# A change to a kernel

A Trainium2 kernel in raw Bass. Each change is traced through the code before it is run; then its result is given, and at the end why.

## The inputs

From the reference program:

~~~python
kernel_name = 'mk_cond_resid_d4_seqx_r4_f9c2e6'
~~~

The reference program's inputs, by name, type and shape:

~~~text
x: float32 [2, 1024, 256]
cond_64: float32 [2, 64]
fside_16xSxS_0: float32 [16, 1024, 1024]
mask_BxS_bf1: bool [2, 1024]
mask_BxS_bk0: bool [2, 1024]
L0_cond_wt: float32 [8, 256]
L0_cond_wg: float32 [8, 64]
L0_cond_w_gate: float32 [8, 256, 128]
L0_cond_w_up: float32 [8, 256, 128]
L0_cond_w_down: float32 [8, 128, 256]
L0_cond_sw_gate: float32 [256, 256]
L0_cond_sw_up: float32 [256, 256]
L0_cond_sw_down: float32 [256, 256]
L1_cond_g_norm: float32 [256]
L1_cond_Wq: float32 [256, 1024]
L1_cond_Wkv: float32 [256, 128]
L1_cond_q_scale: float32 [64]
L1_cond_k_scale: float32 [64]
L1_cond_null_attn_bias: float32 [16]
L1_cond_w0: float32 [1, 256]
L1_cond_b0: float32 [256]
L1_cond_g0: float32 [256]
L1_cond_w1: float32 [256, 256]
L1_cond_b1: float32 [256]
L1_cond_g1: float32 [256]
L1_cond_w2: float32 [256, 16]
L1_cond_b2: float32 [16]
L1_cond_Wout: float32 [1024, 256]
L1_cond_g_out: float32 [256]
L2_cond_g_in: float32 [256]
L2_cond_null_attn_bias: float32 [16]
L2_cond_Wq: float32 [256, 1024]
L2_cond_Wkv: float32 [256, 128]
L2_cond_Wo: float32 [1024, 256]
L2_cond_g_out: float32 [256]
L3_cond_g_norm: float32 [256]
L3_cond_Wq: float32 [256, 1024]
L3_cond_Wkv: float32 [256, 128]
L3_cond_q_scale: float32 [64]
L3_cond_k_scale: float32 [64]
L3_cond_null_attn_bias: float32 [16]
L3_cond_w0: float32 [1, 256]
L3_cond_b0: float32 [256]
L3_cond_g0: float32 [256]
L3_cond_w1: float32 [256, 256]
L3_cond_b1: float32 [256]
L3_cond_g1: float32 [256]
L3_cond_w2: float32 [256, 16]
L3_cond_b2: float32 [16]
L3_cond_Wout: float32 [1024, 256]
L3_cond_g_out: float32 [256]
~~~

## The kernel

This version passes the check below. Parts that the changes do not touch are left out, as marked.

~~~python
from contextlib import ExitStack, contextmanager
from itertools import count
import numpy as np
import concourse.bass as bass
from concourse import mybir
F32 = mybir.dt.float32
FR = mybir.dt.float32r
U8 = mybir.dt.uint8
U32 = mybir.dt.uint32
ALU = mybir.AluOpType
ACT = mybir.ActivationFunctionType
AX = mybir.AxisListType
P = 128
B, S, D = 2, 1024, 256
NT = S // P
NTT = B * NT
KD = D // P
H, DH = 16, 64
# ... lines 19 to 22 left out
BANK = 512
# ... lines 24 to 41 left out
    def __init__(self, eng, sem, start=0):
        self.eng, self.sem, self.start, self.n = eng, sem, start, 0
    def step(self, instruction):
        instruction.then_inc(self.sem, 1)
        self.n += 1
    def settle(self):
        self.eng.wait_ge(self.sem, self.start + self.n)
# ... lines 49 to 53 left out
def start(eng, sems, marks, *names):
    for name in names:
        eng.sem_inc(sems[name], marks[name])
# ... lines 57 to 60 left out
        def sb(name, shape, dt=F32):
            return stack.enter_context(nc.sbuf_tensor(f"{name}_{serial}", shape, dt))
# ... lines 63 to 67 left out
def f32(ap):
    return ap.bitcast(F32)
# ... lines 70 to 74 left out
def moe_route(nc, t, x, wt_t, cond_t, wg_t):
    names = ["x_in", "w_in", "x_tr", "x_hi", "x_lo", "w_hl", "logits", "dve", "exp_in", "exp_out"]
    with tensors(nc) as (sb, ps):
# ... lines 78 to 92 left out
        tr = [ps(f"route_tr{n}", [P, KD * P]) for n in range(2)]
        lp = ps("route_lp", [P, NTT, E])
        with Phase(nc, t, names) as (block, s):
# ... lines 96 to 108 left out
            def _(eng):
                eng.wait_ge(s["w_in"], 80)
                eng.wait_ge(s["x_in"], 64)
                for n in range(NTT):
                    if n >= 2:
                        eng.wait_ge(s["x_lo"], n - 1)
                    for k in range(KD):
                        last = eng.transpose(tr[n % 2][:, k * P:(k + 1) * P],
# ... lines 117 to 127 left out
            def _(eng):
                for n in range(NTT):
                    eng.wait_ge(s["x_tr"], n + 1)
                    eng.activation(t["xt_h"][:, :, n * P:(n + 1) * P],
                                   tr[n % 2][:].rearrange("p (k i) -> p k i", k=KD), ACT.Copy).then_inc(s["x_hi"], 1)
# ... lines 133 to 135 left out
            def _(eng):
# ... lines 137 to 141 left out
                own.step(eng.tensor_tensor(wt_l[:], wt[:], f32(wt_h[:]), ALU.subtract))
                eng.tensor_copy(cond_b[:], cond[:].unsqueeze(2).to_broadcast([G, B, P])).then_inc(s["w_hl"], 1)
                for n in range(NTT):
                    eng.wait_ge(s["x_hi"], n + 1)
                    eng.tensor_tensor(t["xt_l"][:, :, n * P:(n + 1) * P],
                                      tr[n % 2][:].rearrange("p (k i) -> p k i", k=KD),
                                      f32(t["xt_h"][:, :, n * P:(n + 1) * P]), ALU.subtract).then_inc(s["x_lo"], 1)
                eng.wait_ge(s["logits"], 1)
                own.step(eng.tensor_scalar(logits[:], lp[:], 0.5, None, ALU.mult))
# ... lines 151 to 156 left out
                eng.tensor_tensor(shifted[:], logits[:], top[:, :, 0:1].to_broadcast([P, NTT, E]),
                                  ALU.subtract).then_inc(s["exp_in"], 1)
# ... lines 159 to 161 left out
                iota = t["iota"][:].unsqueeze(1).to_broadcast([P, NTT, E])
                own.step(eng.tensor_tensor(chosen[:], iota, top_f[:, :, 0:1].to_broadcast([P, NTT, E]), ALU.is_equal))
                own.step(eng.tensor_tensor(other[:], iota, top_f[:, :, 1:2].to_broadcast([P, NTT, E]), ALU.is_equal))
                own.settle()
                own.step(eng.tensor_tensor(chosen[:], chosen[:], other[:], ALU.add))
                eng.wait_ge(s["exp_out"], 1)
                def normalize(eps):
                    own.step(eng.tensor_reduce(total[:], score[:], AX.X, ALU.add))
                    own.settle()
                    if eps:
                        own.step(eng.tensor_scalar(total[:], total[:], eps, None, ALU.add))
# ... lines 173 to 176 left out
                own.step(eng.tensor_tensor(score[:], score[:], inv[:].unsqueeze(2).to_broadcast([P, NTT, E]), ALU.mult))
                own.settle()
                own.step(eng.tensor_tensor(score[:], score[:], chosen[:], ALU.mult))
# ... lines 180 to 183 left out
                own.step(eng.tensor_tensor(t["expert_w"][:, 0:E, :].rearrange("p e n -> p n e"), score[:],
                                           inv[:].unsqueeze(2).to_broadcast([P, NTT, E]), ALU.mult))
                own.settle()
def moe_experts(nc, t, w_gate, w_up, w_down):
# ... lines 188 to 193 left out
    with tensors(nc) as (sb, ps):
# ... lines 195 to 209 left out
        with Phase(nc, t, names) as (block, s):
# ... lines 211 to 258 left out
            def _(eng):
                start(eng, s, marks, "slope", "hid_hi")
                with eng.Fori(0, NU // PAR) as it:
                    turn = Turns(s, it, marks)
                    def slope_of(c):
                        turn.wait(eng, "gu", c + 1)
                        turn.wait(eng, "hidden", c - 1)
                        eng.activation(slope[:, c % 2, :], gate[c % 2][:], ACT.Copy, scale=0.01).then_inc(s["slope"], 1)
                    slope_of(0)
                    for c in range(TURN):
# ... lines 269 to 272 left out
                        eng.activation(hid_h[:, c % 2, :], hid[:, c % 2, :], ACT.Copy).then_inc(s["hid_hi"], 1)
            @block.gpsimd
            def _(eng):
                start(eng, s, marks, "hid_lo")
                with eng.Fori(0, NU // PAR) as it:
                    turn = Turns(s, it, marks)
                    for c in range(TURN):
                        turn.wait(eng, "hid_hi", c + 1)
                        eng.tensor_tensor(hid_l[:, c % 2, :], hid[:, c % 2, :], f32(hid_h[:, c % 2, :]),
                                          ALU.subtract).then_inc(s["hid_lo"], 1)
            @block.vector
            def _(eng):
                start(eng, s, marks, "w_split", "hidden", "added")
                with eng.Fori(0, NU // PAR) as it:
                    turn = Turns(s, it, marks)
                    own = Own(eng, s["dve"], it * marks["dve"])
                    def split(q):
# ... lines 290 to 295 left out
                        eng.tensor_tensor(wl[:, q, :], raw[:, q, :], f32(wh[:, q, :]), ALU.subtract
                                          ).then_inc(s["w_split"], 1)
                    def add_down(c):
# ... lines 299 to 301 left out
                        for i in range(TPC):
                            n = (c % NC) * TPC + i
                            last = eng.scalar_tensor_tensor(t["x"][:, n, :], down[c % 2][:, i, :], unit_w[:, q, n:n + 1],
                                                            t["x"][:, n, :], ALU.mult, ALU.add)
                        last.then_inc(s["added"], 1)
                    split(0)
                    for c in range(TURN):
# ... lines 309 to 316 left out
                        eng.tensor_tensor(hid[:, c % 2, :], leaky[:, c % 2, :], up[c % 2][:], ALU.mult
# ... lines 318 to 321 left out
def relative_bias(nc, t, w):
    names = ["in", "dve", "act_in", "act_out", "tr", "tr_free", "tr_hi", "mm", "pool_in", "pool_out", "out"]
    NS = 2
    with tensors(nc) as (sb, ps):
# ... lines 326 to 338 left out
        tr = [ps(f"rb_tr{n}", [P, KD * P]) for n in range(2)]
        mm = ps("rb_mm", [P, NT, D])
        with Phase(nc, t, names) as (block, s):
# ... lines 342 to 357 left out
            def _(eng):
# ... lines 359 to 366 left out
                for full, hi, lo in ((w1, w1h, w1l), (w2, w2h, w2l)):
                    own.step(eng.tensor_tensor(lo[:], full[:], f32(hi[:]), ALU.subtract))
                for n in range(NT):
                    own.step(eng.scalar_tensor_tensor(h[:, n, :], vec["w0"][:], t["dist"][:, n:n + 1], vec["b0"][:],
                                                      ALU.mult, ALU.add))
                for layer in range(NS):
                    g = vec[f"g{layer}"]
                    if layer:
                        eng.wait_ge(s["mm"], 1)
                        own.step(eng.tensor_tensor(h[:], mm[:], vec["b1"][:].unsqueeze(1).to_broadcast([P, NT, D]),
                                                   ALU.add))
# ... lines 378 to 384 left out
                    eng.tensor_scalar(rstd[:], mv[:, :, 1], EPS, None, ALU.add).then_inc(s["act_in"], 1)
# ... lines 386 to 388 left out
                    for n in range(NT):
                        own.step(eng.tensor_scalar(h[:, n, :], h[:, n, :], mv[:, n, 0:1], rstd[:, n:n + 1],
                                                   ALU.subtract, ALU.mult))
                    own.settle()
                    eng.tensor_tensor(h[:], h[:], g[:].unsqueeze(1).to_broadcast([P, NT, D]), ALU.mult
                                      ).then_inc(s["act_in"], 1)
                    eng.wait_ge(s["act_out"], 2 * layer + 2)
                    own.step(eng.tensor_scalar(e[:], e[:], 1.0, None, ALU.add))
# ... lines 397 to 399 left out
                    eng.tensor_tensor(h[:], h[:], e[:], ALU.mult).then_inc(s["pool_out"], 1)
                    for n in range(NT):
                        eng.wait_ge(s["tr_hi"], NT * layer + n + 1)
                        eng.tensor_tensor(htl[:, :, n * P:(n + 1) * P], tr[n % 2][:].rearrange("p (k i) -> p k i", k=KD),
                                          f32(hth[:, :, n * P:(n + 1) * P]), ALU.subtract).then_inc(s["tr_free"], 1)
                eng.wait_ge(s["mm"], 2)
                eng.tensor_scalar(brow[:, 0:S], mm[0:H, 0:S // D, :].rearrange("p a b -> p (a b)"), b2[:], None, ALU.add
                                  ).then_inc(s["out"], 1)
            @block.scalar
            def _(eng):
                for layer in range(NS):
                    eng.wait_ge(s["act_in"], 2 * layer + 1)
                    eng.activation(rstd[:], rstd[:], ACT.Sqrt).then_inc(s["act_out"], 1)
                    eng.wait_ge(s["act_in"], 2 * layer + 2)
                    eng.activation(e[:], h[:], ACT.Exp, scale=-1.0).then_inc(s["act_out"], 1)
                    for n in range(NT):
                        if layer and n == 0:
                            eng.wait_ge(s["mm"], 1)
                        eng.wait_ge(s["tr"], NT * layer + n + 1)
                        eng.activation(hth[:, :, n * P:(n + 1) * P], tr[n % 2][:].rearrange("p (k i) -> p k i", k=KD),
                                       ACT.Copy).then_inc(s["tr_hi"], 1)
            @block.tensor
            def _(eng):
                for layer in range(NS):
                    eng.wait_ge(s["pool_out"], layer + 1)
                    for n in range(NT):
                        if NT * layer + n >= 2:
                            eng.wait_ge(s["tr_free"], NT * layer + n - 1)
                        for k in range(KD):
                            last = eng.transpose(tr[n % 2][:, k * P:(k + 1) * P], h[:, n, k * P:(k + 1) * P],
                                                 t["ident"][:])
                        last.then_inc(s["tr"], 1)
# ... lines 432 to 445 left out
def layer_weights(nc, t, w, cond, normed):
    names = ["in", "dve", "act", "fold", "null_mm", "pool"]
    with tensors(nc) as (sb, ps):
# ... lines 449 to 455 left out
        qs = sb("lw_qs", [P, DH])
        ss = sb("lw_ss", [P, 1])
        v0 = sb("lw_v0", [P, 1])
        v0m = sb("lw_v0m", [P, NPAIR * H])
        vps = ps("lw_vps", [H, D])
        n_in = 16 * (9 + 2 * normed)
        with Phase(nc, t, names) as (block, s):
            @block.sync
            def _(eng):
                def load(dst, src):
                    eng.dma_start(dst, src).then_inc(s["in"], 16)
                load(wq[:], w["Wq"].rearrange("(k p) n -> p k n", p=P))
                load(wx[:, :, 0:2 * DH], w["Wkv"].rearrange("(k p) n -> p k n", p=P))
                load(gain[:], w["g_norm"])
                load(k0[:], rows(cond[0, :]))
                for c in range(2):
                    load(v0[c * DH:(c + 1) * DH, :], cond[1, :].rearrange("(d o) -> d o", o=1))
                if normed:
                    load(t["kscale"][:], rows(w["k_scale"]))
                    load(qs[:], rows(w["q_scale"]))
                load(t["null_bias"][:], rows(w["null_attn_bias"]))
                load(t["gain_out"][:], rows(w["g_out"]))
                load(wo[:], w["Wout"].rearrange("(a p) n -> p a n", p=P))
                eng.wait_ge(s["in"], n_in)
            @block.vector
            def _(eng):
                own = Own(eng, s["dve"])
                own.step(eng.memset(v0m[:], 0.0))
                eng.wait_ge(s["in"], n_in)
                own.settle()
                for c in range(2):
                    last = eng.tensor_copy(v0m[c * DH:(c + 1) * DH, c:c + (H + 2) * (NPAIR - 1) + 1:H + 2],
                                           v0[c * DH:(c + 1) * DH, :].to_broadcast([DH, NPAIR]))
                last.then_inc(s["fold"], 1)
                for k in range(KD):
                    own.step(eng.tensor_scalar(wq[:, k, :], wq[:, k, :], gain[:, k:k + 1], None, ALU.mult))
                    own.step(eng.tensor_scalar(wx[:, k, 0:2 * DH], wx[:, k, 0:2 * DH], gain[:, k:k + 1], None, ALU.mult))
                if normed:
                    own.step(eng.scalar_tensor_tensor(t["kscale"][:], t["kscale"][:], 8.0, qs[:], ALU.mult, ALU.mult))
                    own.step(eng.tensor_tensor(k0n[:], k0[:], k0[:], ALU.mult))
                    own.settle()
                    own.step(eng.tensor_reduce(ss[:], k0n[:], AX.X, ALU.add))
                    own.settle()
                    eng.sem_inc(s["pool"], 1)
                    eng.wait_ge(s["act"], 1)
                    own.step(eng.tensor_scalar(ss[:], ss[:], 1e-12, None, ALU.max))
                    own.settle()
                    own.step(eng.reciprocal(ss[:], ss[:]))
                    own.settle()
                    own.step(eng.scalar_tensor_tensor(k0n[:], k0[:], ss[:, 0:1], t["kscale"][:], ALU.mult, ALU.mult))
                else:
                    own.step(eng.tensor_scalar(k0n[:], k0[:], DH ** -0.5, None, ALU.mult))
                own.settle()
                for k in range(KD):
                    own.step(eng.tensor_tensor(prod[:, k, :].rearrange("p (h d) -> p h d", h=H),
                                               wq[:, k, :].rearrange("p (h d) -> p h d", h=H),
                                               k0n[:].unsqueeze(1).to_broadcast([P, H, DH]), ALU.mult))
                own.settle()
                for k in range(KD):
                    own.step(eng.tensor_reduce(wx[:, k, 2 * DH:], prod[:, k, :].rearrange("p (h d) -> p h d", h=H),
                                               AX.X, ALU.add))
                own.settle()
                for full, hi in ((wq, "wq_h"), (wx, "wx_h"), (wo, "wo_h")):
                    own.step(eng.tensor_copy(t[hi][:], full[:]))
                own.settle()
                for full, hi, lo in ((wq, "wq_h", "wq_l"), (wx, "wx_h", "wx_l"), (wo, "wo_h", "wo_l")):
                    own.step(eng.tensor_tensor(t[lo][:], full[:], f32(t[hi][:]), ALU.subtract))
                eng.wait_ge(s["null_mm"], 1)
                own.step(eng.tensor_copy(t["null_out"][:], vps[:]))
                own.settle()
            @block.scalar
            def _(eng):
                if normed:
                    eng.wait_ge(s["pool"], 1)
                    eng.activation(ss[:], ss[:], ACT.Sqrt).then_inc(s["act"], 1)
            @block.tensor
            def _(eng):
                eng.wait_ge(s["in"], n_in)
                eng.wait_ge(s["fold"], 1)
                for a in range(NPAIR):
                    last = eng.matmul(vps[:], v0m[:, a * H:(a + 1) * H], wo[:, a, :], start=a == 0, stop=a == NPAIR - 1)
                last.then_inc(s["null_mm"], 1)
def project(nc, t, b, mask, normed):
    names = ["mask_in", "dve", "var", "std", "xn", "xtr", "xt_hi", "xt_lo", "q", "kv", "q_copy", "kv_copy", "sumsq",
# ... lines 540 to 545 stand in the diff
        xb = sb("pj_xb", [P, NT, D])
        stats = sb("pj_stats", [P, NT, 6])
# ... lines 548 to 554 stand in the diff
        ss = sb("pj_ss", [P, 2, H + 1])
        kn = sb("pj_kn", [P, DH])
        nul = sb("pj_nul", [P, H])
        qhl = sb("pj_qhl", [P, 2, H, 2 * DH], FR)
        khl = sb("pj_khl", [P, 2, 2 * P], FR)
        qt = sb("pj_qt", [P, 2, H, P], FR)
        xtr = ps("pj_xtr", [P, BANK])[:, 0:KD * P]
        qps = [ps(f"pj_q{n}", [P, H * DH]) for n in range(2)]
        kvp = ps("pj_kv", [P, BANK])
        trs = [ps(f"pj_tr{n}", [P, NG * P]) for n in range(2)]
        with Phase(nc, t, names) as (block, s):
            @block.sync
            def _(eng):
                eng.dma_start(mask8[:], mask[bass.ds(b, 1), :, :].rearrange("o p t -> p (o t)")
                              ).then_inc(s["mask_in"], 16)
                for n in range(NT):
                    eng.wait_ge(s["out"], GR * (n + 1))
                    eng.dma_start(t["q_dram"][:, :, n * P:(n + 1) * P].rearrange("h p i -> p h i"), f32(qt[:, n % 2, :, :])
                                  ).then_inc(s[f"store{n % 2}"], 16)
                eng.wait_ge(s["mask_in"], 16)
                eng.wait_ge(s["store0"], 16 * NT // 2)
                eng.wait_ge(s["store1"], 16 * NT // 2)
            @block.tensor
            def _(eng):
                def x_transpose(n):
                    eng.wait_ge(s["xn"], n + 1)
                    if n:
                        eng.wait_ge(s["xt_lo"], n)
                    for k in range(KD):
                        last = eng.transpose(xtr[:, k * P:(k + 1) * P], xb[:, n, k * P:(k + 1) * P], t["ident"][:])
                    last.then_inc(s["xtr"], 1)
# ... lines 586 to 592 stand in the diff
                            last = three_products(eng, qps[n % 2][:, c * BANK:(c + 1) * BANK], left[k],
                                                  [t[x][:, k, c * BANK:(c + 1) * BANK] for x in ("wq_h", "wq_l")],
                                                  k == 0, k == KD - 1)
                    last.then_inc(s["q"], 1)
                    if n:
                        eng.wait_ge(s["kv_copy"], n)
                    for k in range(KD):
                        last = three_products(eng, kvp[:, 0:2 * DH + H], left[k], [t[x][:, k, :] for x in ("wx_h", "wx_l")],
                                              k == 0, k == KD - 1)
                    last.then_inc(s["kv"], 1)
                def head_transposes(n):
                    for g in range(GR):
                        m = n * GR + g
                        if g == 0:
                            eng.wait_ge(s["k_ready"], n + 1)
                            blocks = [khl[:, n % 2, c * P:(c + 1) * P] for c in range(2)]
                        else:
                            eng.wait_ge(s["q_lo"], n + 1)
                            blocks = [qhl[:, n % 2, (g - 1) * NG + c, :] for c in range(NG)]
                        if m >= 2:
                            eng.wait_ge(s["out"], m - 1)
                        for c, block in enumerate(blocks):
# ... lines 615 to 627 stand in the diff
                if m:
                    eng.wait_ge(s["out"], m)
                if g == 0:
                    copy(t["k_hh"][:, n * P:(n + 1) * P], trs[m % 2][:, 0:P])
                    copy(t["k_lp"][:, n * P:(n + 1) * P], trs[m % 2][:, P:2 * P]).then_inc(s["out"], 1)
                else:
                    if n >= 2:
                        eng.wait_ge(s[f"store{n % 2}"], 16 * (n // 2))
                    copy(qt[:, n % 2, (g - 1) * NG:g * NG, :].rearrange("p h i -> p (h i)"), trs[m % 2][:]
                         ).then_inc(s["out"], 1)
            @block.vector
            def _(eng):
                own = Own(eng, s["dve"])
                for tile in (0, 1):
                    own.step(eng.memset(f32(khl[:, tile, P:2 * P]), 0.0))
                own.step(eng.tensor_copy(xb[:], t["x"][:, bass.ds(b * NT, NT), :]))
                eng.wait_ge(s["mask_in"], 16)
                own.step(eng.tensor_copy(pen[:], mask8[:]))
                own.settle()
                own.step(eng.tensor_scalar(pen[:], pen[:], BIG, -BIG, ALU.mult, ALU.add))
                for n in range(NT):
                    own.step(eng.bn_stats(stats[:, n, :], xb[:, n, :]))
                own.settle()
                for n in range(NT):
                    own.step(eng.bn_aggr(mv[:, n, :], stats[:, n, :]))
                own.settle()
                eng.tensor_scalar(rstd[:], mv[:, :, 1], EPS, None, ALU.add).then_inc(s["var"], 1)
                eng.wait_ge(s["std"], 1)
                own.step(eng.reciprocal(rstd[:], rstd[:]))
                own.settle()
                for n in range(NT):
                    eng.tensor_scalar(xb[:, n, :], xb[:, n, :], mv[:, n, 0:1], rstd[:, n:n + 1],
                                      ALU.subtract, ALU.mult).then_inc(s["xn"], 1)
                def x_low(n):
# ... lines 662 to 697 stand in the diff
                        eng.wait_ge(s["tr"], GR * (n - 2) + 1)
                    own.settle()
                    own.step(eng.tensor_copy(khl[:, c, 0:DH], kn[:]))
                    own.step(eng.tensor_copy(khl[:, c, DH:2 * DH], kn[:]))
                    own.step(eng.tensor_copy(khl[:, c, 3 * DH:3 * DH + 1], pen[:, n:n + 1]))
                    own.step(eng.scalar_tensor_tensor(t["neg_null"][:, n, :], nul[:], -1.0, t["null_bias"][:],
                                                      ALU.mult, ALU.subtract))
# ... lines 705 to 719 stand in the diff
                    return eng.activation(out, in_, ACT.Copy)
                eng.wait_ge(s["var"], 1)
                eng.activation(rstd[:], rstd[:], ACT.Sqrt).then_inc(s["std"], 1)
                def x_high(n):
# ... lines 724 to 759 stand in the diff
    GU = 8
    NGRP = U // GU
    TURNS = NPAIR // HP
    NBIAS = 4
    VSTEPS = 4
    SKEW = VSTEPS + 1
    toeplitz = bias is None
    n_bias = HP * 2 if toeplitz else U
    pieces, starts = [], []
    for u in range(U):
        n = (u // 2) % NT + 1
        starts.append(len(pieces))
        pieces += [(at, min(4, n - at)) for at in range(0, n, 4)]
    NPC = len(pieces)
    assert NPC % 2 == 0 and U % NBIAS == 0 and NGRP % 2 == 0
    def first(u):
        return u // U * NPC + starts[u % U]
    marks = dict(qk=U, biased=U, exp=U, tr=NPC, ev_a=NPC // 2, ev_d=NPC // 2, pv=NGRP, null_d=NGRP, null_e=NGRP,
                 inv_b=NGRP, bc=NGRP, bc_s=NGRP, out=NGRP, diag=U, nulls=HP, sums=3 * NGRP)
    names = list(marks) + ["q0", "q1", "ones", "gate"] + [f"bias{n}" for n in range(NBIAS)]
    NARROW = BANK - P
    def weights_at(g, j):
        full = 4 * (g % 2)
        return min(j, full) * BANK + max(0, j - full) * NARROW
    def unit(u):
        tile = (u // 2) % NT
        return u % U // (2 * NT), tile, u % 2, (tile + 1) * P
    def run(eng, step):
        def steps(it, at, to, has):
            for u in range(at, to):
                step(it, u, has)
        def peeled(it):
            return lambda n, per: 0 <= it * per + n < TURNS * per
        steps(-1, U - 2, U + SKEW, peeled(-1))
        with eng.Fori(0, TURNS - 1) as it:
            steps(it, SKEW, U + SKEW, lambda n, per: True)
        steps(TURNS - 1, SKEW, U + SKEW, peeled(TURNS - 1))
    with tensors(nc) as (sb, ps):
        q_hl = sb("at_q_hl", [P, HP, 2, S], FR)
        q_h1 = sb("at_q_h1", [P, HP, 2, S], FR)
        bt = sb("at_bias", [P, NBIAS, S])
        neg = sb("at_neg", [P, 2, S])
        prob = sb("at_prob", [P, 2, S])
        pt = [sb(f"at_pt{n}", [P, 2, 4 * n * BANK + 3 * NARROW + BANK]) for n in range(2)]
        nmax, rsum, nd, p0, inv = (sb(f"at_{n}", [P, 2, GU]) for n in ("nmax", "rsum", "nd", "p0", "inv"))
        inv_b = sb("at_inv_b", [P, GU, DH])
        bc_s = sb("at_bc_s", [P, BANK])
        nn = sb("at_nn", [P, NT, 2 * HP])
        s_ps = [ps(f"at_s{n}", [P, S]) for n in range(2)]
        t_ps = [ps(f"at_t{n}", [P, BANK]) for n in range(2)]
        o_ps = ps("at_o", [P, BANK])
        b_ps = ps("at_b", [P, BANK])
        def evacuate(eng, turn, u, n, copy, parity, name):
            m = first(u) + n
            if m >= first(u + 1) or m % 2 != parity:
                return
            turn.wait(eng, "tr", m + 1)
            turn.wait(eng, "pv", u // GU - 1)
            at, blocks = pieces[m % NPC]
            col = ((u // 2) % 4) * P
            g = u // GU % 2
            here = weights_at(g, at) + col
            one = pt[g][:, u % 2, here:here + P]
            pitch = BANK if at < 4 * g else NARROW
            copy(bass.AP(one.tensor, one.offset, [one.ap[0], [pitch, blocks], [1, P]]),
                 t_ps[parity][:, 0:blocks * P].rearrange("p (c i) -> p c i", i=P)).then_inc(s[name], 1)
        with Phase(nc, t, names) as (block, s):
            @block.sync
            def _(eng):
                if toeplitz:
                    eng.wait_ge(t["bands_sem"], t["bands_n"])
                with eng.Fori(0, TURNS) as it:
                    turn = Turns(s, it, marks)
                    def queries(p):
                        turn.wait(eng, "qk", (p + 1) * 2 * NT - U)
                        two = bass.ds(it * 2 * HP + 2 * p, 2)
                        eng.dma_start(f32(q_hl[:, p, :, :]), t["q_dram"][two, :, :].rearrange("h p i -> p h i")
                                      ).then_inc(s[f"q{p}"], 16)
                        eng.dma_start(f32(q_h1[0:DH, p, :, :]), t["q_dram"][two, 0:DH, :].rearrange("h p i -> p h i")
                                      ).then_inc(s[f"q{p}"], 16)
# ... lines 840 to 860 left out
            def _(eng):
# ... lines 862 to 875 left out
                def transposes(turn, u, n):
# ... lines 877 to 885 left out
                    last.then_inc(s["tr"], 1)
# ... lines 887 to 908 left out
                def step(it, u, has):
                    turn = Turns(s, it, marks)
                    if has(u + 2, U):
                        logits(it, u + 2)
                    if has(u, U):
                        transposes(turn, u, 0)
                        transposes(turn, u, 1)
                    g = u // GU - 1
                    if u % GU < VSTEPS and has(g, NGRP):
                        values(turn, g, u % GU)
                    if u % GU == 2 and has(g, NGRP):
                        broadcast(turn, g)
                start(eng, s, marks, "qk", "tr", "pv", "bc")
# ... lines 922 to 924 left out
            def _(eng):
# ... lines 926 to 930 left out
                def null_logits(turn, it, pair):
                    p = pair % HP
                    turn.wait(eng, "null_d", 2 * (pair - HP) + 2)
                    eng.sem_inc(s["gate"], 1)
# ... lines 935 to 937 left out
                def add_bias(turn, it, u):
# ... lines 939 to 946 left out
                    eng.sem_inc(s["gate"], 1)
                    eng.tensor_tensor_reduce(
                        out=neg[:, u % 2, 0:width], in0=s_ps[u % 2][:, 0:width], in1=bt[:, slot, lo:lo + width],
                        scale=-1.0, scalar=nn[:, tile, 2 * p + side:2 * p + side + 1], op0=ALU.add, op1=ALU.min,
# ... lines 951 to 955 left out
                def null_shift(turn, g):
# ... lines 957 to 959 left out
                    eng.tensor_tensor(per_tile(nd, g), per_tile(nmax, g), nn[:, tiles(g), 2 * p:2 * p + 2], ALU.subtract
                                      ).then_inc(s["null_d"], 1)
                def sums(turn, it, g):
# ... lines 963 to 965 left out
                    eng.tensor_tensor(inv[:, c, :], p0[:, c, :], rsum[:, c, :], ALU.add).then_inc(s["sums"], 1)
# ... lines 967 to 969 left out
                    eng.tensor_tensor(t["null_w"][:, tiles(g), bass.ds(it * 2 * HP + 2 * (g // 2), 2)],
                                      per_tile(p0, g), per_tile(inv, g), ALU.mult).then_inc(s["sums"], 1)
                    turn.wait(eng, "bc", g)
                    eng.tensor_copy(inv_b[:], inv[:, c, :].unsqueeze(2).to_broadcast([P, GU, DH])
                                    ).then_inc(s["inv_b"], 1)
                def output(turn, it, g):
# ... lines 976 to 978 left out
                    eng.tensor_tensor(t["o_t"][:, bass.ds(it * HP + g // 2, 1), at:at + BANK
                                               ].rearrange("p o i -> p (o i)"),
                                      o_ps[:], bc_s[:], ALU.mult).then_inc(s["out"], 1)
                def step(it, u, has):
                    turn = Turns(s, it, marks)
                    if has(u + 2, U):
                        if (u + 2) % (2 * NT) == 0:
                            null_logits(turn, it, (u + 2) // (2 * NT))
                        add_bias(turn, it, u + 2)
                    if has(u, U):
                        evacuate(eng, turn, u, 0, eng.tensor_copy, 1, "ev_d")
                        evacuate(eng, turn, u, 1, eng.tensor_copy, 1, "ev_d")
                        if u % GU == GU - 1:
                            null_shift(turn, u // GU)
                    g = u // GU - 1
                    if u % GU == 0 and has(g, NGRP):
                        sums(turn, it, g)
                    if u % GU == VSTEPS and has(g, NGRP):
                        output(turn, it, g)
# ... lines 998 to 1000 left out
            def _(eng):
                def copy(out, in_):
                    return eng.activation(out, in_, ACT.Copy)
                def exponent(turn, u):
# ... lines 1005 to 1007 left out
                    turn.wait(eng, "tr", first(u - 1))
# ... lines 1009 to 1015 left out
                def copy_broadcast(turn, g):
                    turn.wait(eng, "bc", g + 1)
                    turn.wait(eng, "out", g)
                    copy(bc_s[:], b_ps[:]).then_inc(s["bc_s"], 1)
                def step(it, u, has):
                    turn = Turns(s, it, marks)
                    if has(u + 1, U):
                        exponent(turn, u + 1)
                    g = u // GU - 1
                    if u % GU == VSTEPS and has(g, NGRP):
                        copy_broadcast(turn, g)
                    if has(u, U):
                        evacuate(eng, turn, u, 0, copy, 0, "ev_a")
                        evacuate(eng, turn, u, 1, copy, 0, "ev_a")
                        if u % GU == GU - 1:
                            null_exponent(turn, u // GU)
                start(eng, s, marks, "exp", "ev_a", "null_e", "bc_s")
                run(eng, step)
            if not toeplitz:
                @block.gpsimd
                def _(eng):
                    start(eng, s, marks, "diag")
                    with eng.Fori(0, TURNS) as it:
                        for u in range(U):
# ... lines 1040 to 1042 left out
                            eng.sem_inc(s["gate"], 1)
# ... lines 1044 to 1046 left out
def close_layer(nc, t, b, out):
    names = ["o_hi", "o_lo", "n_tr", "n_copy", "y", "y_copy", "var", "std", "dve", "scaled", "added", "stored"]
    with tensors(nc) as (sb, ps):
# ... lines 1050 to 1057 left out
        with Phase(nc, t, names) as (block, s):
            @block.scalar
            def _(eng):
                for n in range(NT):
                    if n >= 2:
                        eng.wait_ge(s["y"], n - 1)
                    eng.activation(oh[:, n % 2, :, :], t["o_t"][:, :, n * P:(n + 1) * P], ACT.Copy).then_inc(s["o_hi"], 1)
                    eng.wait_ge(s["n_tr"], n + 1)
                    eng.activation(nwt[:, n % 2, :], nps[n % 2][:, 0:P], ACT.Copy).then_inc(s["n_copy"], 1)
                    if n:
                        eng.wait_ge(s["y"], n)
                        eng.activation(y[:, n - 1, :], yps[(n - 1) % 2][:, 0:D], ACT.Copy).then_inc(s["y_copy"], 1)
                eng.wait_ge(s["y"], NT)
                eng.activation(y[:, NT - 1, :], yps[(NT - 1) % 2][:, 0:D], ACT.Copy).then_inc(s["y_copy"], 1)
                eng.wait_ge(s["var"], 1)
                eng.activation(rstd[:], rstd[:], ACT.Sqrt).then_inc(s["std"], 1)
# ... lines 1074 to 1089 left out
            def _(eng):
                own = Own(eng, s["dve"])
                for n in range(NT):
                    eng.wait_ge(s["o_hi"], n + 1)
                    eng.tensor_tensor(ol[:, n % 2, :, :], t["o_t"][:, :, n * P:(n + 1) * P], f32(oh[:, n % 2, :, :]),
                                      ALU.subtract).then_inc(s["o_lo"], 1)
# ... lines 1096 to 1104 left out
                eng.tensor_scalar(rstd[:], mv[:, :, 1], EPS, None, ALU.add).then_inc(s["var"], 1)
# ... lines 1106 to 1108 left out
                for n in range(NT):
                    own.step(eng.tensor_scalar(y[:, n, :], y[:, n, :], mv[:, n, 0:1], rstd[:, n:n + 1],
                                               ALU.subtract, ALU.mult))
                own.settle()
                own.step(eng.tensor_tensor(y[:], y[:], t["gain_out"][:].unsqueeze(1).to_broadcast([P, NT, D]), ALU.mult))
                own.settle()
                x = t["x"][:, bass.ds(b * NT, NT), :]
                if out is None:
                    own.step(eng.tensor_tensor(x, x, y[:], ALU.add))
                    own.settle()
                else:
                    eng.tensor_tensor(y[:], x, y[:], ALU.add).then_inc(s["added"], 1)
# ... lines 1121 to 1127 left out
def program(nc, a, out):
    q_dram = nc.dram_tensor("q_dram", [H, P, S], F32, kind="Internal").ap()
    brow = nc.dram_tensor("brow_dram", [H, BROW], F32, kind="Internal").ap()
    with ExitStack() as stack, tensors(nc) as (sb, _):
# ... lines 1132 to 1147 left out
        for layer, normed in ((1, True), (2, False), (3, True)):
            w = {n: a[f"L{layer}_{n}"] for n in WEIGHTS[layer]}
            if not normed:
                w = {{"g_in": "g_norm", "Wo": "Wout"}.get(n, n): ap for n, ap in w.items()}
            if normed:
                t["bands_n"] += 16
                relative_bias(nc, t, w)
            with tensors(nc) as (sbl, _):
# ... lines 1156 to 1169 left out
                layer_weights(nc, t, w, a["cond"], normed)
                with nc.Fori(0, B) as b:
                    project(nc, t, b, a["mask_f"] if normed else a["mask_k"], normed)
                    attend(nc, t, None if normed else a["fside"])
# ... lines 1174 to 1208 left out
~~~

## The check

Each version is built for the chip and then run in the instruction-level simulator with its race detector on. The run must end, and the outputs must be finite and agree with the reference within bounds. A version can fail by a data race, a semaphore race, a deadlock, NaN or inf, wrong values, a read of memory that it has not written, or a refusal by the build. The simulator fills memory that was never written with NaN and refuses most reads of bytes that still belong to an earlier tile.

## Change 1, to the kernel above

~~~diff
--- before.py
+++ after.py
@@ -540,6 +540,9 @@
              "norm", "q_ready", "q_hi", "q_lo", "k_ready", "tr", "out", "store0", "store1"]
     NG = 4
     GR = 1 + H // NG
+    BY_DVE, BY_ACT = (0, 3), (1, 2, 4)
+    LAG = 2
+    NQ = 3
     with tensors(nc) as (sb, ps):
         mask8 = sb("pj_mask8", [P, NT], U8)
         pen = sb("pj_pen", [P, NT])
@@ -548,7 +551,7 @@
         mv = sb("pj_mv", [P, NT, 2])
         rstd = sb("pj_rstd", [P, NT])
         xth, xtl = (sb(f"pj_xt{n}", [P, KD, S], FR) for n in "hl")
-        qs = sb("pj_qs", [P, 2, H * DH])
+        qs = sb("pj_qs", [P, NQ, H * DH])
         sq = sb("pj_sq", [P, 2, H * DH])
         kvs = sb("pj_kvs", [P, 2, 2 * DH + H])
         ksq = sb("pj_ksq", [P, DH])
@@ -586,7 +589,7 @@
                 def projections(n):
                     eng.wait_ge(s["xt_lo"], n + 1)
                     if n >= 2:
-                        eng.wait_ge(s["q_lo"], n - 1)
+                        eng.wait_ge(s["q_copy"], n - 1)
                     left = [[x[:, k, n * P:(n + 1) * P] for x in (xth, xtl)] for k in range(KD)]
                     for c in range(H * DH // BANK):
                         for k in range(KD):
@@ -615,13 +618,15 @@
                             last = eng.transpose(trs[m % 2][:, c * P:(c + 1) * P].bitcast(FR), block, t["ident_r"][:])
                         last.then_inc(s["tr"], 1)
                 x_transpose(0)
-                for n in range(NT):
-                    projections(n)
+                for n in range(NT + LAG):
+                    if n < NT:
+                        projections(n)
                     if n + 1 < NT:
                         x_transpose(n + 1)
-                    if n:
-                        head_transposes(n - 1)
-                head_transposes(NT - 1)
+                    if n >= LAG:
+                        head_transposes(n - LAG)
+            def heads(n):
+                return qs[:, n % NQ, :].rearrange("p (h d) -> p h d", h=H)
             def evacuate(eng, n, g, copy):
                 m = n * GR + g
                 eng.wait_ge(s["tr"], m + 1)
@@ -662,36 +667,33 @@
                     eng.wait_ge(s["xt_hi"], n + 1)
                     eng.tensor_tensor(xtl[:, :, n * P:(n + 1) * P], xtr.rearrange("p (k i) -> p k i", k=KD),
                                       f32(xth[:, :, n * P:(n + 1) * P]), ALU.subtract).then_inc(s["xt_lo"], 1)
-                x_low(0)
-                for n in range(NT):
-                    if n + 1 < NT:
-                        x_low(n + 1)
+                def sum_squares(n):
+                    eng.wait_ge(s["kv_copy"], n + 1)
+                    eng.wait_ge(s["q_copy"], n + 1)
+                    if n:
+                        eng.wait_ge(s["sumsq"], n)
+                    own.step(eng.tensor_tensor(ksq[:], kvs[:, n % 2, 0:DH], kvs[:, n % 2, 0:DH], ALU.mult))
+                    own.step(eng.tensor_reduce(ss[:, n % 2, 0:H], sq[:, n % 2, :].rearrange("p (h d) -> p h d", h=H),
+                                               AX.X, ALU.add))
+                    own.settle()
+                    eng.tensor_reduce(ss[:, n % 2, H:H + 1], ksq[:], AX.X, ALU.add).then_inc(s["sumsq"], 1)
+                def keys(n):
                     c = n % 2
-                    eng.wait_ge(s["kv_copy"], n + 1)
                     if n:
                         eng.wait_ge(s["k_ready"], n)
-                    heads = sq[:, c, :].rearrange("p (h d) -> p h d", h=H)
                     if normed:
-                        own.step(eng.tensor_tensor(ksq[:], kvs[:, c, 0:DH], kvs[:, c, 0:DH], ALU.mult))
-                        own.settle()
-                        own.step(eng.tensor_reduce(ss[:, c, H:H + 1], ksq[:], AX.X, ALU.add))
-                        eng.wait_ge(s["q_copy"], n + 1)
-                        own.step(eng.tensor_reduce(ss[:, c, 0:H], heads, AX.X, ALU.add))
-                        own.settle()
-                        eng.sem_inc(s["sumsq"], 1)
                         eng.wait_ge(s["norm"], n + 1)
                         own.step(eng.tensor_scalar(ss[:, c, :], ss[:, c, :], 1e-12, None, ALU.max))
                         own.settle()
                         own.step(eng.reciprocal(ss[:, c, :], ss[:, c, :]))
                         own.settle()
+                        eng.tensor_tensor(heads(n), heads(n), ss[:, c, 0:H].unsqueeze(2).to_broadcast([P, H, DH]), ALU.mult
+                                          ).then_inc(s["q_ready"], 1)
                         own.step(eng.scalar_tensor_tensor(kn[:], kvs[:, c, 0:DH], ss[:, c, H:H + 1], t["kscale"][:],
                                                           ALU.mult, ALU.mult))
                         own.step(eng.tensor_tensor(nul[:], kvs[:, c, 2 * DH:], ss[:, c, 0:H], ALU.mult))
-                        eng.tensor_tensor(qs[:, c, :].rearrange("p (h d) -> p h d", h=H),
-                                          qs[:, c, :].rearrange("p (h d) -> p h d", h=H),
-                                          ss[:, c, 0:H].unsqueeze(2).to_broadcast([P, H, DH]), ALU.mult
-                                          ).then_inc(s["q_ready"], 1)
                     else:
+                        eng.wait_ge(s["kv_copy"], n + 1)
                         own.step(eng.tensor_scalar(kn[:], kvs[:, c, 0:DH], DH ** -0.5, None, ALU.mult))
                         own.step(eng.tensor_copy(nul[:], kvs[:, c, 2 * DH:]))
                     if n >= 2:
@@ -705,15 +707,23 @@
                     own.settle()
                     eng.tensor_tensor(khl[:, c, 2 * DH:3 * DH], kn[:], f32(khl[:, c, 0:DH]), ALU.subtract
                                       ).then_inc(s["k_ready"], 1)
+                def q_low(n):
                     eng.wait_ge(s["q_hi"], n + 1)
-                    source = (qs[:, c, :] if normed else qps[c][:]).rearrange("p (h d) -> p h d", h=H)
-                    eng.tensor_tensor(qhl[:, c, :, DH:], source, f32(qhl[:, c, :, 0:DH]), ALU.subtract
+                    eng.tensor_tensor(qhl[:, n % 2, :, DH:], heads(n), f32(qhl[:, n % 2, :, 0:DH]), ALU.subtract
                                       ).then_inc(s["q_lo"], 1)
-                    if n:
-                        for g in range(0, GR, 2):
-                            evacuate(eng, n - 1, g, eng.tensor_copy)
-                for g in range(0, GR, 2):
-                    evacuate(eng, NT - 1, g, eng.tensor_copy)
+                x_low(0)
+                for n in range(NT + LAG):
+                    if n + 1 < NT:
+                        x_low(n + 1)
+                    if LAG <= n < NT + LAG:
+                        q_low(n - LAG)
+                    if 1 <= n <= NT:
+                        keys(n - 1)
+                    if normed and n < NT:
+                        sum_squares(n)
+                    if n >= LAG:
+                        for g in BY_DVE:
+                            evacuate(eng, n - LAG, g, eng.tensor_copy)
             @block.scalar
             def _(eng):
                 def copy(out, in_):
@@ -724,36 +734,44 @@
                     eng.wait_ge(s["xtr"], n + 1)
                     eng.activation(xth[:, :, n * P:(n + 1) * P], xtr.rearrange("p (k i) -> p k i", k=KD), ACT.Copy
                                    ).then_inc(s["xt_hi"], 1)
+                def copies(n):
+                    c = n % 2
+                    eng.wait_ge(s["q"], n + 1)
+                    if n >= NQ:
+                        eng.wait_ge(s["q_lo"], n - NQ + 1)
+                    q_copied = eng.activation(qs[:, n % NQ, :], qps[c][:], ACT.Copy)
+                    if normed:
+                        if n >= 2:
+                            eng.wait_ge(s["sumsq"], n - 1)
+                        q_copied = eng.activation(sq[:, c, :], qps[c][:], ACT.Square)
+                    q_copied.then_inc(s["q_copy"], 1)
+                    eng.wait_ge(s["kv"], n + 1)
+                    if n >= 2:
+                        eng.wait_ge(s["k_ready"], n - 1)
+                    eng.activation(t["v"][:, n, :], kvp[:, DH:2 * DH], ACT.Copy)
+                    eng.activation(kvs[:, c, :], kvp[:, 0:2 * DH + H], ACT.Copy).then_inc(s["kv_copy"], 1)
+                def norms(n):
+                    eng.wait_ge(s["sumsq"], n + 1)
+                    eng.activation(ss[:, n % 2, :], ss[:, n % 2, :], ACT.Sqrt).then_inc(s["norm"], 1)
+                def q_high(n):
+                    if normed:
+                        eng.wait_ge(s["q_ready"], n + 1)
+                    if n >= 2:
+                        eng.wait_ge(s["tr"], GR * (n - 1))
+                    eng.activation(qhl[:, n % 2, :, 0:DH], heads(n), ACT.Copy).then_inc(s["q_hi"], 1)
                 x_high(0)
-                for n in range(NT):
-                    c = n % 2
+                for n in range(NT + LAG):
                     if n + 1 < NT:
                         x_high(n + 1)
-                    if n >= 2:
-                        eng.wait_ge(s["q_lo"], n - 1)
-                        eng.wait_ge(s["k_ready"], n - 1)
-                    if normed:
-                        eng.wait_ge(s["q"], n + 1)
-                        eng.activation(qs[:, c, :], qps[c][:], ACT.Copy)
-                        eng.activation(sq[:, c, :], qps[c][:], ACT.Square).then_inc(s["q_copy"], 1)
-                    eng.wait_ge(s["kv"], n + 1)
-                    eng.activation(t["v"][:, n, :], kvp[:, DH:2 * DH], ACT.Copy)
-                    eng.activation(kvs[:, c, :], kvp[:, 0:2 * DH + H], ACT.Copy).then_inc(s["kv_copy"], 1)
-                    if normed:
-                        eng.wait_ge(s["sumsq"], n + 1)
-                        eng.activation(ss[:, c, :], ss[:, c, :], ACT.Sqrt).then_inc(s["norm"], 1)
-                        eng.wait_ge(s["q_ready"], n + 1)
-                    else:
-                        eng.wait_ge(s["q"], n + 1)
-                    if n >= 2:
-                        eng.wait_ge(s["tr"], GR * (n - 1))
-                    source = (qs[:, c, :] if normed else qps[c][:]).rearrange("p (h d) -> p h d", h=H)
-                    eng.activation(qhl[:, c, :, 0:DH], source, ACT.Copy).then_inc(s["q_hi"], 1)
-                    if n:
-                        for g in range(1, GR, 2):
-                            evacuate(eng, n - 1, g, copy)
-                for g in range(1, GR, 2):
-                    evacuate(eng, NT - 1, g, copy)
+                    if normed and 1 <= n <= NT:
+                        norms(n - 1)
+                    if LAG <= n < NT + LAG:
+                        q_high(n - LAG)
+                    if n < NT:
+                        copies(n)
+                    if n >= LAG:
+                        for g in BY_ACT:
+                            evacuate(eng, n - LAG, g, copy)
 def attend(nc, t, bias):
     HP = 2
     U = HP * NT * 2
~~~

### Trace

1. The hunks in order.
 - Constants `BY_DVE`, `BY_ACT`, `LAG = 2`, `NQ = 3`.
 - `qs` grows from 2 to 3 slots.
 - `projections(n)` waits on `q_copy` instead of `q_lo`.
 - The PE loop runs to `NT + LAG`, with head transposes two tiles late; `heads(n)` names slot `n % 3` of `qs`.
 - The Vector body becomes `sum_squares`, `keys`, `q_low`, evacuating g = 0, 3.
 - The Scalar body becomes `copies`, `norms`, `q_high`, evacuating g = 1, 2, 4. The unnormed layer now goes through `qs` too.

2. Space. `qs` adds 1024*4 = 4096 bytes per partition. The printed project tiles come to about 80 KiB: `xb` 8, `xth`/`xtl` 16, `qs` 12, `sq` 8, `qhl` 16, `qt` 16, the rest small. The printed attend tiles pass 110 KiB (`q_hl` 16, `q_h1` 16, `bt` 16, `neg` 8, `prob` 8, `pt` 43). Attend runs inside the same loop body over the same layer tensors, so the phase that grew is not the peak. PSUM is unchanged: `xtr` 1, `qps` 4, `kvp` 1, `trs` 2, which is 8 banks.

3. Can PE overwrite `qps[n % 2]` too early? `projections(2)` waits `q_copy >= 1`. In the normed case `q_copied` is the Square, issued after the Copy on ScalarE, a queue the Trainium skill gives as strict FIFO; both read `qps`. In the unnormed case the increment is on the Copy. `q_high` and `q_low` now read `heads(n)`, so nobody touches `qps` after `q_copy`. Tile 7 waits `q_copy >= 6`, which is tile 5. The replaced wait is sufficient.

4. `qs` slot reuse. `copies(3)` writes slot 0 after `q_lo >= 1`. `q_low(0)` was its last reader and itself waited `q_hi >= 1`, so `q_high(0)` is done; the in-place multiply came before through `q_ready`. `copies(7)` waits `q_lo >= 5`, tile 4, also slot 1. Correct.

5. `sq`, `kvs`, `ss`, `ksq`. `copies(2)` waits `sumsq >= 1` before the Square into `sq[0]`. The `sumsq` increment sits on the `ksq` reduce, issued after `own.settle()` covered the reduce that reads `sq`. `kvs[0]` is rewritten after `k_ready >= 1`; `kn` and `nul`, its readers in `keys(0)`, are settled before that increment is issued. `ksq` is rewritten after `sumsq >= n`. `ss[c]` is rewritten by `sum_squares(2)` in trip 2, after `keys(0)` in trip 1 and after `keys(1)` waited `k_ready >= 1`; that lies behind the reads in `keys(0)`. `norms` has finished too, since `keys(0)` waited `norm >= 1`. No overlap is left.

6. First reads in normed `keys(n)`. It no longer waits for `kv_copy` or `q_copy` in its own lines. Does it read `kvs` and `qs` unordered? `sum_squares(n)` ran one trip earlier on the same queue and waited both at n + 1. The unnormed branch keeps its own `eng.wait_ge(s["kv_copy"], n + 1)`. The Sqrt of all of `ss[:, n % 2, :]` sees both reductions, because the 0:H part settled before the last one was issued.

7. Unnormed `q_high(n)` reads `qs` written by `copies(n)` on ScalarE with no direct wait. The Trainium skill warns that program order does not make a same-engine read-after-write safe, citing a ScalarE accumulator case too. Is there an indirect order?
 - n = 0: `q_high(0)` is in trip 2 after `x_high(3)`, which waits `xtr >= 4`; PE issued that transpose after `projections(2)` waited `q_copy >= 1`. The same holds up to n = 4.
 - n = 5: `copies(6)` waits `kv >= 7`, and PE issued those matmuls after `kv_copy >= 6`, an increment on an instruction behind the qs Copy in the queue. n = 6 likewise with `kv >= 8`.
 - n = 7: in trip 8 the Vector queue runs `keys(7)`, waiting `kv_copy >= 8`, before evacuating m = 30. Scalar's g = 1 evacuation, m = 31, waits `out >= 31`, then trip 9 runs `q_high(7)`. Every tile has a chain.

8. `qhl` and `khl`. `q_high(n)` waits `tr >= 5*(n - 1)`: all of tile n - 2 transposed before the slot is refilled; `q_low` follows through `q_hi`. `keys(n)` keeps the wait `GR * (n - 2) + 1`, the key transpose of tile n - 2. `kn` and `nul` are guarded by `k_ready >= n` and the settle ahead of it. Closed.

9. Evacuation. Order in m is 0 Vector, 1 and 2 Scalar, 3 Vector, 4 Scalar, 5 Vector. Each waits `out >= m`, so the increments from two engines form one chain and no wait can be met by the wrong increment. PE writes `trs[m % 2]` after `out >= m - 1`, meaning m - 2 is emptied. `qt[n % 2]` is guarded by `store` at 16*(n//2) for every g >= 1. Together the tuples cover 0 to 4 exactly once.

10. Deadlock, trip 0: PE does transpose 0, projections 0, transpose 1; Scalar `x_high(0)`, `x_high(1)`, `copies(0)`; Vector `x_low(0)`, `x_low(1)`, `sum_squares(0)`. Every wait points backward or at an engine that can proceed.
 Middle trip 4, normed: Scalar `x_high(5)` needs PE `projections(4)`, which needs `kv_copy >= 4` from trip 3. `norms(3)` needs `sum_squares(3)`, trip 3. `q_high(2)` needs `keys(2)`, trip 3. Vector `q_low(2)` follows `q_high(2)`; `keys(3)` follows `norms(3)`; `sum_squares(4)` needs `copies(4)`, which needs `q_lo >= 2`, `sumsq >= 3` and `k_ready >= 3`, all from trip 3 or earlier. PE heads of tile 2 need `k_ready >= 3` and `q_lo >= 3`, already ahead of the evacuations. Vector m = 10 then frees Scalar m = 11 and 12, then Vector 13 and Scalar 14; PE's m = 12 needs only `out >= 11`. No circle.

11. Tail: trip 8 runs `norms(7)`, `q_high(6)`, `q_low(6)`, `keys(7)` and tile 6; trip 9 runs `q_high(7)`, `q_low(7)` and tile 7. Sync waits `out >= 40`, then both stores. In the unnormed layer the last `q_copy` (8) has no direct waiter; it precedes `kv_copy` 8 on the FIFO queue, and `keys(7)` waits for that. Phase's clearing lines are left out; nothing printed puts a clear ahead of it. All own steps are settled inside `keys` and `sum_squares`.

12. Operands: Copy and Square on ScalarE read PSUM and write SBUF, the Vector products are SBUF only, and GpSimd is not involved. The arithmetic is the same in another order. The riskiest new access is the unnormed read of `qs` in `q_high(7)`, closed by `keys(7)`'s `kv_copy` wait and then `out >= 31`. A pass is forecast, with residual doubt over how the detector treats that indirect chain and the unwaited last `q_copy`.

Verdict before the run: it passes the check (chance of passing: 88 in 100).

### Result

The version passed the check.

## Why change 1 passed

A near version deadlocked:

~~~text
DeadlockException: Deadlock detected!
simulate(): machine quiescent with 20 timeline(s) still parked — deadlock:
  core 0 I-1469: parked on SemWait { wait: SyncWait { sync_type: semaphore, id: 120, ant_name: Some("phase19"), wait_mode: sem_ge_imm, wait_value: Some(5), wait_reg: None }, receive_overhead_ns: 0 }
  core 0 I-1574: parked on SemWait { wait: SyncWait { sync_type: semaphore, id: 120, ant_name: Some("phase19"), wait_mode: sem_ge_imm, wait_value: Some(1), wait_reg: None }, receive_overhead_ns: 29 }
[cut]
~~~

From that version to this one:

~~~diff
--- before.py
+++ after.py
@@ -713,16 +713,16 @@
                                       ).then_inc(s["q_lo"], 1)
                 x_low(0)
-                for n in range(NT + LAG + 1):
+                for n in range(NT + LAG):
                     if n + 1 < NT:
                         x_low(n + 1)
                     if LAG <= n < NT + LAG:
                         q_low(n - LAG)
-                    if n > LAG:
-                        for g in BY_DVE:
-                            evacuate(eng, n - LAG - 1, g, eng.tensor_copy)
                     if 1 <= n <= NT:
                         keys(n - 1)
                     if normed and n < NT:
                         sum_squares(n)
+                    if n >= LAG:
+                        for g in BY_DVE:
+                            evacuate(eng, n - LAG, g, eng.tensor_copy)
             @block.scalar
             def _(eng):
@@ -761,5 +761,5 @@
                     eng.activation(qhl[:, n % 2, :, 0:DH], heads(n), ACT.Copy).then_inc(s["q_hi"], 1)
                 x_high(0)
-                for n in range(NT + LAG + 1):
+                for n in range(NT + LAG):
                     if n + 1 < NT:
                         x_high(n + 1)
@@ -768,9 +768,9 @@
                     if LAG <= n < NT + LAG:
                         q_high(n - LAG)
-                    if n > LAG:
-                        for g in BY_ACT:
-                            evacuate(eng, n - LAG - 1, g, copy)
                     if n < NT:
                         copies(n)
+                    if n >= LAG:
+                        for g in BY_ACT:
+                            evacuate(eng, n - LAG, g, copy)
 def attend(nc, t, bias):
     HP = 2
~~~

The weakest place is the loop through `out`, the semaphore that frees `trs`. In PE trip 2, `head_transposes(0)` reaches m = 2 and runs `eng.wait_ge(s["out"], m - 1)`, so `out` >= 1. Only afterwards does PE trip 3 issue `x_transpose(4)`. Scalar's `x_high(4)` waits for that transpose, and Vector's `x_low(4)` waits for `x_high(4)`; both open trip 3.

The passing version evacuates tile 0 at the end of trip 2, with `evacuate(eng, n - LAG, g, eng.tensor_copy)` and its Scalar twin. Before them stand only waits that can be met without `out`, such as `copies(2)` on `projections(2)`.

The near version evacuated tile `n - LAG - 1`, hence tile 0 in trip 3, behind `x_low(4)` and `x_high(4)`. PE waited for `out` >= 1, Scalar for PE, Vector for Scalar. The message fits: both waits are on id 120, `phase19`. Counting from 0, `out` is entry 19 of `names`, so I-1574 (value 1) is likely PE at m = 2 and I-1469 (value 5) sync's `GR * (n + 1)` at n = 0. `Phase` is left out, so that naming is likely rather than certain.

The rule comes from the code: queue order plus two `trs` buffers.

On a chip. No chip run of this version is shown, and a pass in the simulator leaves that open.

The trace in hindsight. The forecast was right. Step 10 decided it, but closed the deadlock question only in part: it says `x_high(5)` "needs PE `projections(4)`" and omits that PE must first finish `head_transposes(1)`, whose m = 9 waits `out` >= 8. Trip 3's evacuations supply that, so its conclusion holds.

Step 2: "`pt` 43" is false. The two tiles take 13312 + 29696 = 43008 bytes, 42 KiB; the printed attend tiles still total about 110.4 KiB. Step 12's "Copy and Square on ScalarE read PSUM" is too wide: the Copy in `q_high` reads `heads(n)`, which is `qs` in SBUF.

The pass settles, for the simulator, the doubts about the indirect `qs` order in step 7 and the last `q_copy` in step 11. Step 11 named the left-out `Phase` clears as unseen.

To carry over. When evacuation of double-buffered PSUM is delayed in a software pipeline, check that the evacuation which frees PE stands ahead of any wait, on the evacuating engines, for work that PE queues after its blocked instruction.
